# A change to a kernel

A Trainium2 kernel in raw Bass. Each change is traced through the code before it is run; then its result is given, and at the end why.

## The inputs

The reference program's inputs, by name, type and shape:

~~~text
x: float32 [16, 112, 112, 96]
L0_conv_qkv_w: float32 [96, 288]
L0_conv_qkv_b: float32 [288]
L0_conv_proj_w: float32 [96, 96]
L0_conv_proj_b: float32 [96]
L0_conv_rel_bias: float32 [169, 3]
L0_conv_ln1_g: float32 [96]
L0_conv_ln1_b: float32 [96]
L0_conv_ln2_g: float32 [96]
L0_conv_ln2_b: float32 [96]
L0_conv_fc1_w: float32 [96, 384]
L0_conv_fc1_b: float32 [384]
L0_conv_fc2_w: float32 [384, 96]
L0_conv_fc2_b: float32 [96]
L1_conv_dw_kernel: float32 [3, 3, 1, 96]
L1_conv_dw_bias: float32 [96]
L1_conv_pw_kernel: float32 [1, 1, 96, 96]
L1_conv_pw_bias: float32 [96]
L1_conv_gamma: float32 [96]
L1_conv_beta: float32 [96]
L1_conv_moving_mean: float32 [96]
L1_conv_moving_var: float32 [96]
~~~

## The kernel

This version passes the check below. Parts that the changes do not touch are left out, as marked.

~~~python
from contextlib import ExitStack
import numpy as np
import concourse.bass as bass
from concourse import mybir
ALU = mybir.AluOpType
ACT = mybir.ActivationFunctionType
F32 = mybir.dt.float32
AX_X = mybir.AxisListType.X
WS, SHIFT = 7, 3
NT = WS * WS
HW, C, HEADS = 112, 96, 3
HD = C // HEADS
NWIN = HW // WS
TOK = WS * HW
PT_ = WS * NWIN
HALF = TOK // 2
HID = 4 * C
MC = HID // 128
PAIRS = NWIN // 2
GROUPS = [(0, 3), (3, 3), (6, 2)]
HEAD_ORDER = ((0, 1, 2), (2, 0, 1))
HALVES = ((0, 4), (4, 3))
SCALE = float(HD) ** -0.5
LN_EPS, BN_EPS = 1e-4, 1e-3
MASKED = -100.0
MAP_W = HW + 2
AREA = 10
AREAS = 5
TOP_ROWS, LOW_ROWS = 5, 2
ACT_NORM = HALVES[0][1]
LOOP_FIRST = 6
BIAS_LOADS = NT + 1
KEYS = 4 * 16
UNROLL = 4
def swin_conv_kernel(nc, x, qkv_w, qkv_b, proj_w, proj_b, rel_bias_rt, ln1_g, ln1_b, ln2_g, ln2_b,
                     fc1_w, fc1_b, fc2_w, fc2_b, dw_kernel, dw_bias, pw_kernel, pw_bias, gamma, beta,
                     moving_mean, moving_var, eye, rolled_eye, mask, head_blocks, out):
    B = x.shape[0]
    NS = B * NWIN
    LOOPS = (NS - 3 - LOOP_FIRST) // UNROLL
    x_chunks = x.rearrange("b h (c j) f -> (b h c) (j f)", j=WS)
    out_rows = out.rearrange("b h w f -> (b h) w f")
    def nth(strip, tiles, tile):
        if isinstance(strip, int) and strip > NS - 1:
            return tiles * NS
        return tiles * strip + tile + 1
    def wait(eng, sem, count):
        if isinstance(count, int) and count <= 0:
            return
        eng.wait_ge(sem, count)
    def has(strip):
        return not isinstance(strip, int) or 0 <= strip < NS
    def start(value, most):
        if isinstance(value, int):
            return value
        return nc.s_assert_within(value, 0, most,
                                  skip_runtime_bounds_check_because="it follows from the strip's number")
    def steps(eng, step, first=-2):
        for t in range(first, LOOP_FIRST):
            step(t, t % UNROLL)
        with eng.Fori(0, LOOPS) as it:
            for u in range(UNROLL):
                step(it * UNROLL + (LOOP_FIRST + u), (LOOP_FIRST + u) % UNROLL)
        for t in range(LOOP_FIRST + UNROLL * LOOPS, NS + 4):
            step(t, t % UNROLL)
    def is_zero(value, period):
        return 1 - (value + period - 1) // period
    def area_of_strip(s):
        k = s % NWIN
        own = k % 2 + (k + 1) // NWIN + is_zero(s % (2 * NWIN), 2 * NWIN) * 3 \
            + is_zero((s + NWIN) % (2 * NWIN), 2 * NWIN) * 4
        return own * AREA
    def area_below_strip(s):
        k = (s + 1) % NWIN
        below = k % 2 + (k + 1) // NWIN + is_zero((s + 1) % (2 * NWIN), 2 * NWIN) * 4 \
            + is_zero((s + 1 + NWIN) % (2 * NWIN), 2 * NWIN) * 3
        return below * AREA
    with ExitStack() as ctx:
        def sb(name, *shape):
            return ctx.enter_context(nc.sbuf_tensor(name, list(shape), F32))
        def sem(name):
            return ctx.enter_context(nc.semaphore(name))
        ident = sb("ident", 128, 128)
        roll = sb("roll", PT_, PT_)
        heads = sb("heads", 128, 4, C)
        table = sb("table", 128, 2, PAIRS * HEADS, NT)
        wqkv = sb("wqkv", C, 2 * C + 4 * HD)
        wproj = sb("wproj", C + 1, C)
        w1 = sb("w1", C, HID)
        w2 = sb("w2", 128, MC, C)
        wpw = sb("wpw", C + 1, C)
        taps = sb("taps", C, 9)
        cols = sb("cols", C, 8)
        bqkv = sb("bqkv", C, 3)
        bfc1 = sb("bfc1", 128, MC)
        minus_half = sb("minus_half", 128, WS)
        table_load = sb("table_load", 1, 2)
        x_in = sb("x_in", PT_, 4, WS, C)
        xn = sb("xn", PT_, WS, C)
        x1 = sb("x1", PT_, WS, C)
        x1n = sb("x1n", PT_, WS, C)
        o_tile = sb("o_tile", HW, 2, WS, C)
        xT = sb("xT", C, NWIN, 64)
        qT = sb("qT", C, TOK + 16)
        kT = sb("kT", C, TOK)
        kbd = sb("kbd", C, HEADS + 1, TOK)
        prob = sb("prob", 128, PAIRS * HEADS, 64)
        vbd = sb("vbd", 128, 2, NWIN * C)
        probT = sb("probT", 128, 4, 3, 128)
        attnT = sb("attnT", C + 1, NT, NWIN)
        x1T = sb("x1T", C, TOK)
        hT = sb("hT", 128, MC, TOK)
        acc = sb("acc", C + 1, 2, WS, HW)
        ymap = sb("ymap", C, AREAS * AREA, MAP_W)
        smax = sb("smax", 128, PAIRS * HEADS)
        ssum = sb("ssum", 128, PAIRS * HEADS)
        srec = sb("srec", 128, PAIRS * HEADS)
        ln = [{name: sb(f"{name}{i}", PT_, *shape) for name, shape in
               (("stats", (WS, 6)), ("sum", (WS,)), ("diff", (WS,)), ("dev", (WS,)), ("between", (WS,)),
                ("within", (WS,)), ("minus_mean", (WS,)), ("var_eps", (WS,)), ("rstd", (WS,)),
                ("offset", (WS,)))} for i in (1, 2)]
        bank = [ctx.enter_context(nc.psum_tensor(f"bank{i}", [128, 512], F32)) for i in range(8)]
        const_loaded, rows_loaded = sem("const_loaded"), sem("rows_loaded")
        bias_loaded, row_moved = sem("bias_loaded"), sem("row_moved")
        pool_cleared, dve_set, pe_set, pool_set = sem("pool_cleared"), sem("dve_set"), sem("pe_set"), sem("pool_set")
        dve_cleared, row_step = sem("dve_cleared"), sem("row_step")
        x_loaded = [sem(f"x_loaded{i}") for i in range(4)]
        out_stored = [sem(f"out_stored{i}") for i in range(2)]
# ... lines 129 to 147 left out
        xn_rest, x1n_rest = sem("xn_rest"), sem("x1n_rest")
        bias0 = hT[:, 0, 0:HEADS * NT]
        maskt = hT[:, 1, 0:4 * NT].rearrange("p (a b m) -> p a b m", a=2, b=2)
        pw_raw = hT[0:C, 2, 0:C]
# ... lines 152 to 163 left out
        def _(sp):
# ... lines 165 to 172 left out
            ] + [(cols[:, i:i + 1], v.rearrange("(f u) -> f u", u=1))
                 for i, v in enumerate((ln1_g, ln1_b, ln2_g, ln2_b, fc2_b, dw_bias, gamma, moving_var))]
            for dst, src in const:
                sp.dma_start(dst, src).then_inc(const_loaded, 16)
            for dst, src in ((proj_b_row, proj_b), (pw_b_row, pw_bias), (beta_row, beta),
                             (mean_row, moving_mean)):
                sp.dma_start(dst, src.rearrange("(u f) -> u f", u=1)).then_inc(rows_loaded, 16)
            def load(t, phase):
                s = t + 3
                if not has(s):
                    return
                slot = (phase + 3) % UNROLL
                wait(sp, x1_ready, nth(t - 1, 2, 1))
                image, k = s // NWIN, s % NWIN
                first = (image * HW + k * WS + SHIFT) * NWIN
                wrapped = (image * HW + (k + 1) % NWIN * WS) * NWIN
                top = (WS - SHIFT) * NWIN
                dst = x_in[:, slot].rearrange("p j f -> p (j f)")
                sp.dma_start(dst[0:top], x_chunks[bass.ds(start(first, B * HW * NWIN - top), top)]).then_inc(x_loaded[slot], 16)
                sp.dma_start(dst[top:PT_], x_chunks[bass.ds(start(wrapped, B * HW * NWIN - (PT_ - top)), PT_ - top)]).then_inc(x_loaded[slot], 16)
            def spread_keys(t):
                if not has(t + 1):
                    return
                wait(sp, s_psum, nth(t, 3, 2))
                wait(sp, k_copied, nth(t + 1, 2, 1))
                for h, part in ((0, 1), (1, 2), (2, 0), (2, 3)):
                    hp = slice(h * HD, (h + 1) * HD)
                    sp.dma_start(kbd[hp, part, :], kT[hp, :]).then_inc(k_ready, 16)
            def store(t, phase):
                i = t - 4
                if not has(i):
                    return
                slot = phase % 2
                wait(sp, out_ready, nth(i, 2, 1))
                image, k = i // NWIN, (i + 1) % NWIN
                top = image * HW + k * WS + 2
                low = image * HW + (k + 1) % NWIN * WS
                for row, at, n in ((top, 0, TOP_ROWS), (low, TOP_ROWS, LOW_ROWS)):
                    sp.dma_start(out_rows[bass.ds(start(row, B * HW - n), n)].rearrange("r w f -> w r f"),
                                 o_tile[:, slot, at:at + n]).then_inc(out_stored[slot], 16)
            def step(t, phase):
                load(t, phase)
                spread_keys(t)
                store(t, phase)
            load(-3, 1)
            load(-2, 2)
            sp.wait_ge(dve_set, 6)
            sp.dma_start(wproj[C:C + 1], proj_row).then_inc(row_moved, 16)
            sp.wait_ge(dve_set, 11)
            sp.dma_start(wpw[C:C + 1], pw_row).then_inc(row_moved, 16)
            sp.wait_ge(pool_cleared, 1)
            side = 2 * WS - 1
            for jx in range(WS):
                for ry in range(WS):
                    n = jx * WS + ry
                    src = rel_bias_rt[:, WS - 1 - jx:side - jx, WS - 1 - ry:side - ry]
                    sp.dma_start(bias0[n:n + 1], src).then_inc(bias_loaded, 16)
            sp.wait_ge(bias_loaded, 16 * NT)
            sp.dma_start(bias0[64:64 + NT], bias0[0:NT]).then_inc(bias_loaded, 16)
            sp.wait_ge(dve_cleared, 1)
            steps(sp, step, first=-1)
            stores = [(NS + 1) // 2, NS // 2]
            sp.wait_ge(out_stored[1], 32 * stores[0])
            sp.wait_ge(out_stored[0], 32 * stores[1])
        @block.tensor
        def _(pe):
            pe.wait_ge(const_loaded, 16 * 20)
            pe.wait_ge(rows_loaded, 16 * 4)
            for i in range(3):
                pe.matmul(bank[0][0:C, i:i + 1], qkv_raw[:, i * C:(i + 1) * C], cols[:, 1:2], start=True, stop=True)
            for m in range(MC):
                pe.matmul(bank[1][:, m:m + 1], w1_raw[:, m * 128:(m + 1) * 128], cols[:, 3:4], start=True, stop=True)
            pe.matmul(bank[2][0:1, 0:C], cols[:, 5:6], pw_raw, start=True, stop=True).then_inc(pe_set, 1)
            pe.wait_ge(dve_set, 3)
            pe.matmul(bank[3][0:1, 0:C], bqkv[:, 2:3], wproj[0:C], start=True, stop=True).then_inc(pe_set, 1)
            pe.wait_ge(dve_set, 10)
            pe.matmul(bank[4][0:C, 0:C], ones, bn_diag, start=True, stop=True).then_inc(pe_set, 1)
            pe.wait_ge(dve_set, 12)
            pe.wait_ge(row_moved, 32)
            pe.wait_ge(pool_cleared, 2)
            pe.wait_ge(dve_cleared, 1)
            def scores(t):
                if not has(t):
                    return
                wait(pe, q_ready, nth(t, 2, 1))
                wait(pe, k_ready, KEYS * nth(t, 1, 0))
                for g, (first, n) in enumerate(GROUPS):
                    if g == 0:
                        wait(pe, xt_ready, nth(t + 1, 2, 1))
                    elif g == 1:
                        wait(pe, y_ready, nth(t - 2, 2, 1))
                    else:
                        wait(pe, ymap_ready, nth(t - 2, 2, 1))
                    for p in range(n):
                        for side in range(2):
                            w = 2 * (first + p) + side
                            mm = pe.matmul(bank[g][64 * side:64 * side + 64, p * HEADS * NT:(p + 1) * HEADS * NT],
                                           qT[:, w * NT:w * NT + 64],
                                           kbd[:, 1 - (first + p) % 2:4 - (first + p) % 2, w * NT:(w + 1) * NT],
                                           start=True, stop=True)
                    mm.then_inc(s_psum, 1)
            def queries_keys(t):
                if not has(t + 1):
                    return
                wait(pe, xt_ready, nth(t + 1, 2, 1))
                for u in range(2):
                    if u == 0:
                        wait(pe, pt_ready, nth(t - 1, 4, 1))
                    else:
                        wait(pe, ymap_ready, nth(t - 2, 2, 0))
                    pe.matmul(bank[3 + u][0:C, 0:HALF], wqkv[:, 0:C], xT[:, 8 * u:8 * u + 8, 0:NT],
                              start=True, stop=True).then_inc(q_psum, 1)
                for u in range(2):
                    if u == 0:
                        wait(pe, x1_ready, nth(t - 1, 2, 0))
                    else:
                        wait(pe, o_ready, nth(t - 1, 3, 1))
                    pe.matmul(bank[5 + u][0:C, 0:HALF], wqkv[:, C:2 * C], xT[:, 8 * u:8 * u + 8, 0:NT],
                              start=True, stop=True).then_inc(k_psum, 1)
            def values(t, tiles):
                if not has(t + 1):
                    return
                for i in tiles:
                    wait(pe, s_biased, nth(t, 3, i + 1))
                    for j in range(8):
                        for side in range(2):
                            rhs = wqkv[:, 2 * C + side * 2 * HD:2 * C + (side + 1) * 2 * HD]
                            mm = pe.matmul(bank[1 + i][64 * side:64 * side + 64, j * 2 * HD:(j + 1) * 2 * HD],
                                           xT[:, 8 * i + j], rhs, start=True, stop=True)
                    mm.then_inc(v_psum, 1)
            def turn_x1(t):
                if not has(t - 1):
                    return
                for i, (js, b) in enumerate(((range(4, 7), 0), (range(0, 4), 7))):
                    if i == 0:
                        wait(pe, x1n_rest, nth(t - 1, 1, 0))
                        wait(pe, s_biased, nth(t, 3, 0))
                    else:
                        wait(pe, x1n_ready, nth(t - 1, 1, 0))
                        wait(pe, x1_ready, nth(t - 1, 2, 1))
                    for a, j in enumerate(js):
                        mm = pe.transpose(bank[b][0:C, a * PT_:(a + 1) * PT_], x1n[:, j, :], ident[0:PT_, 0:PT_])
                    mm.then_inc(x1t_psum, 1)
            def hidden(t, half):
                if not has(t - 1):
                    return
                for i in range(MC * half, MC * (half + 1)):
                    m = i % MC
                    first, n = ((0, 4), (4, 3))[half]
# ... lines 322 to 329 left out
                    pe.matmul(bank[5 + i % 3][:, 0:n * PT_], w1[:, m * 128:(m + 1) * 128],
                              x1T[:, first * PT_:(first + n) * PT_], start=True, stop=True).then_inc(h_psum, 1)
            def second_layer(t):
                if not has(t - 1):
                    return
                for half, (first, n) in enumerate(((0, 4), (4, 3))):
# ... lines 336 to 341 left out
                    for a in range(n):
                        j = first + a
                        for m in range(MC):
                            mm = pe.matmul(bank[half][0:PT_, a * C:(a + 1) * C], hT[:, m, j * PT_:(j + 1) * PT_],
                                           w2[:, m, :], start=(m == 0), stop=(m == MC - 1))
                    mm.then_inc(y_psum, 1)
            def turn_probs(t, d):
                wait(pe, p_ready, nth(t, 3, (2 * d + 1) // 3))
# ... lines 350 to 357 left out
                for i, slot in enumerate((0, 4, 2)):
                    mm = pe.transpose(b[:, i * 128:(i + 1) * 128], prob[:, 6 * d + slot:6 * d + slot + 2, :], ident[:])
                mm.then_inc(pt_psum, 1)
            def weigh_values(t, phase, d):
                if d == 0:
# ... lines 363 to 370 left out
                for j in range(4):
                    w = 4 * d + j
                    at = (w % 8) * NT
                    side = 64 * (j % 2)
                    for h in range(HEADS):
                        mm = pe.matmul(b[h * HD:(h + 1) * HD, at:at + NT], v[:, w * C + h * HD:w * C + (h + 1) * HD],
                                       probT[:, d, j // 2 if h < 2 else 2, side:side + NT], start=True, stop=True)
                if d > 0:
                    mm.then_inc(o_psum, 1)
            def turn_x(t, i):
                if not has(t + 2):
# ... lines 382 to 389 left out
                for a, j in enumerate(js):
                    mm = pe.transpose(bank[b][0:C, a * PT_:(a + 1) * PT_], xn[:, j, :], perm)
                mm.then_inc(xt_psum, 1)
            def pointwise(t, phase):
                if not has(t - 4):
# ... lines 395 to 397 left out
                for i, ((first, n), b) in enumerate(zip(HALVES, (3, 4))):
# ... lines 399 to 401 left out
                    for a in range(n):
                        mm = pe.matmul(bank[b][0:HW, a * C:(a + 1) * C], acc[:, phase % 2, first + a, :], wpw[:],
                                       start=True, stop=True)
                    mm.then_inc(pw_psum, 1)
            def turn_y(t):
                if not has(t - 1):
                    return
                for i, (first, n, b) in enumerate(((0, 4, 4), (4, 3, 2))):
                    wait(pe, y_ready, nth(t - 1, 2, i))
                    wait(pe, pt_ready, nth(t, 4, i + 2))
                    if i == 0:
                        wait(pe, out_ready, nth(t - 4, 2, 1))
                    for a in range(n):
                        mm = pe.transpose(bank[b][0:C, a * PT_:(a + 1) * PT_], x1[:, first + a, :],
                                          ident[0:PT_, 0:PT_])
                    mm.then_inc(yt_psum, 1)
            def project(t):
                if not has(t):
                    return
                wait(pe, o_ready, nth(t, 3, 2))
                for i, (first, n, b) in enumerate(((0, 4, 5), (4, 3, 7))):
                    if i == 1:
                        wait(pe, xt_ready, nth(t + 2, 2, 0))
                    for a in range(n):
                        j = first + a
                        col = j - SHIFT if j >= SHIFT else j - SHIFT + WS
                        mm = pe.matmul(bank[b][0:PT_, a * C:(a + 1) * C],
                                       attnT[:, col * WS:(col + 1) * WS, :], wproj[:],
                                       start=True, stop=True)
                    mm.then_inc(proj_psum, 1)
            def step(t, phase):
                scores(t)
# ... lines 434 to 438 left out
                hidden(t, 1)
                pointwise(t, phase)
                second_layer(t)
                turn_x(t, 0)
                if has(t):
                    for d in range(3):
                        turn_probs(t, d)
                turn_x(t, 1)
                if has(t):
                    weigh_values(t, phase, 0)
                    turn_probs(t, 3)
                    for d in range(1, 4):
                        weigh_values(t, phase, d)
                turn_y(t)
                project(t)
            steps(pe, step)
        @block.scalar
        def _(act):
            act.wait_ge(dve_set, 12)
            act.wait_ge(pool_cleared, 2)
            act.wait_ge(dve_cleared, 1)
            def exps(t, g):
                if not has(t):
                    return
                first, n = GROUPS[g]
                wait(act, shifted, nth(t, 3, g))
                p = prob[:, HEADS * first:HEADS * (first + n), 0:NT]
                act.activation(p, p, ACT.Exp).then_inc(exp_done, 1)
            def queries(t):
                if not has(t + 1):
                    return
                wait(act, s_psum, nth(t, 3, 2))
                for u in range(2):
                    wait(act, q_psum, nth(t + 1, 2, u))
                    act.activation(qT[:, u * HALF:(u + 1) * HALF], bank[3 + u][0:C, 0:HALF], ACT.Identity,
                                   bias=bqkv[:, 0:1], scale=SCALE).then_inc(q_ready, 1)
            def keys(t):
                if not has(t + 1):
                    return
                wait(act, k_ready, KEYS * nth(t, 1, 0))
                for u in range(2):
                    wait(act, k_psum, nth(t + 1, 2, u))
                    act.activation(kT[:, u * HALF:(u + 1) * HALF], bank[5 + u][0:C, 0:HALF], ACT.Identity,
                                   bias=bqkv[:, 1:2]).then_inc(k_copied, 1)
            def outputs(t, phase):
                if not has(t - 4):
                    return
                slot = phase % 2
                wait(act, out_stored[slot], 32 * ((t - 4) // 2))
                for i, ((first, n), b) in enumerate(zip(HALVES, (3, 4))):
                    wait(act, pw_psum, nth(t - 4, 2, i))
                    act.copy(o_tile[:, slot, first:first + n],
                             bank[b][0:HW, 0:n * C].rearrange("p (r f) -> p r f", r=n)).then_inc(out_ready, 1)
            def normalise(which, s, dst, src, ready):
                b = ln[which]
                wait(act, scale_ready[which], nth(s, 1, 0))
                for j in range(ACT_NORM):
                    last = act.activation(dst[:, j], src[:, j], ACT.Identity, bias=b["offset"][:, j:j + 1],
                                          scale=b["rstd"][:, j:j + 1])
                last.then_inc(ready, 1)
            def x1_turned(t):
                if not has(t - 1):
                    return
                wait(act, h_psum, nth(t - 2, 6, 5))
                for i, (first, n, b) in enumerate(((4, 3, 0), (0, 4, 7))):
                    wait(act, x1t_psum, nth(t - 1, 2, i))
                    act.copy(x1T[:, first * PT_:(first + n) * PT_], bank[b][0:C, 0:n * PT_]).then_inc(x1t_ready, 1)
            def gelus(t):
                if not has(t - 1):
                    return
                act.activation(table_load[:, 1:2], table_load[:, 0:1], ACT.Gelu_apprx_tanh)
                wait(act, y_psum, nth(t - 2, 2, 1))
                for i in range(2 * MC):
                    half, m = i // MC, i % MC
                    first, n = ((0, 4), (4, 3))[half]
                    wait(act, h_psum, nth(t - 1, 6, i))
                    act.activation(hT[:, m, first * PT_:(first + n) * PT_], bank[5 + i % 3][:, 0:n * PT_],
                                   ACT.Gelu_apprx_tanh, bias=bfc1[:, m:m + 1]).then_inc(h_ready, 1)
            def probs_turned(t, tiles):
                if not has(t):
                    return
                wait(act, o_psum, nth(t - 1, 3, 2))
                for d in tiles:
                    wait(act, pt_psum, nth(t, 4, d))
                    act.copy(probT[:, d].rearrange("p i n -> p (i n)"), bank[(2, 3, 4, 2)[d]][:, 0:384])\
                        .then_inc(pt_ready, 1)
            def attention_out(t):
                if not has(t):
                    return
                wait(act, proj_psum, nth(t - 1, 2, 1))
                far = (WS - SHIFT) * WS
                dst = attnT[0:C].rearrange("p n w -> p w n")
                for u, (first, n, b) in enumerate(((0, 8, 5), (8, 4, 6), (12, 4, 7))):
                    wait(act, o_psum, nth(t, 3, u))
                    at = (first % 8) * NT
                    src = bank[b][0:C, at:at + n * NT].rearrange("p (w n) -> p w n", w=n)
                    act.copy(dst[:, first:first + n, 0:far], src[:, :, 0:far])
                    inner = min(n, NWIN - 1 - first)
                    last = act.copy(dst[:, first + 1:first + 1 + inner, far:], src[:, 0:inner, far:])
                    if inner < n:
                        last = act.copy(dst[:, 0, far:], src[:, inner, far:])
                    last.then_inc(o_ready, 1)
            def x_turned(t, i):
                if not has(t + 2):
                    return
                first, n, b = ((0, 4, 7), (4, 3, 0))[i]
                wait(act, v_psum, nth(t + 1, 2, 1))
                wait(act, xt_psum, nth(t + 2, 2, i))
                src = bank[b][0:C, 0:n * PT_].rearrange("p (n w) -> p n w", w=NWIN)
                dst = xT[:].rearrange("p w n -> p n w")[:, first * WS:(first + n) * WS, :]
                act.copy(dst, src).then_inc(xt_ready, 1)
            def into_map(t, phase):
                if not has(t - 1):
                    return
                s = t - 1
                wait(act, top_done, nth(t - 3, 9, 8))
                wait(act, low_done, nth(t - 3, 9, 8))
                area = area_of_strip(s)
                if phase == 0:
                    parts = [(0, 4, area + 2), (4, 3, area + 6 + (s % NWIN + 1) // NWIN)]
                else:
                    parts = [(0, 7, area + 2)]
                parts.append((5, 2, area_below_strip(s)))
                for i, ((first, n), b) in enumerate(zip(HALVES, (4, 2))):
                    wait(act, yt_psum, nth(s, 2, i))
                    src = bank[b][0:C, 0:n * PT_].rearrange("p (j r c) -> p j r c", j=n, r=WS)
                    for r0, nr, row in parts:
                        dst = ymap[:, bass.ds(start(row, AREAS * AREA - nr), nr), 1:1 + HW].rearrange("p r (c j) -> p j r c", j=WS)
                        last = act.activation(dst[:, first:first + n], src[:, :, r0:r0 + nr, :], ACT.Relu,
                                              bias=cols[:, 4:5])
                    last.then_inc(ymap_ready, 1)
            def step(t, phase):
                queries(t)
# ... lines 572 to 575 left out
                x1_turned(t)
                gelus(t)
                for g in range(3):
                    exps(t, g)
                if has(t + 2):
                    wait(act, xt_psum, nth(t + 1, 2, 1))
                    normalise(0, t + 2, xn, x_in[:, (phase + 2) % UNROLL], xn_ready)
                outputs(t, phase)
                probs_turned(t, range(0, 3))
                x_turned(t, 0)
                probs_turned(t, range(3, 4))
                x_turned(t, 1)
                attention_out(t)
                into_map(t, phase)
            steps(act, step)
        @block.vector
        def _(dve):
            dve.memset(attnT[C:C + 1], 1.0)
            dve.memset(acc[C:C + 1], 1.0)
            dve.memset(ones, 1.0).then_inc(dve_set, 1)
            dve.memset(xT[:], 0.0)
            dve.memset(kbd[:], 0.0)
            dve.memset(ymap[:], 0.0).then_inc(dve_cleared, 1)
            dve.wait_ge(const_loaded, 16 * 20)
            dve.wait_ge(rows_loaded, 16 * 4)
            dve.wait_ge(pe_set, 1)
            dve.tensor_tensor(bfc1[:], bank[1][:, 0:MC], bfc1[:], ALU.add).then_inc(dve_set, 1)
            dve.tensor_tensor(bqkv[:], bank[0][0:C, 0:3], bqkv[:], ALU.add).then_inc(dve_set, 1)
            dve.wait_ge(dve_set, 3)
            dve.tensor_scalar(bqkv[:, 0:1], bqkv[:, 0:1], SCALE, None, ALU.mult).then_inc(dve_set, 1)
            dve.tensor_scalar(wqkv[:, 0:2 * C], qkv_raw[:, 0:2 * C], cols[:, 0:1], None, ALU.mult)
            raw_heads = qkv_raw[:, 2 * C:3 * C].rearrange("p (h f) -> p h f", h=HEADS)
            v_heads = wqkv[:, 2 * C:].rearrange("p (h f) -> p h f", h=4)
            dve.tensor_scalar(v_heads[:, 0:2], raw_heads[:, 0:3:2], cols[:, 0:1], None, ALU.mult)
            dve.tensor_scalar(v_heads[:, 2:4], raw_heads[:, 1:3], cols[:, 0:1], None, ALU.mult)\
                .then_inc(dve_set, 1)
            dve.wait_ge(pe_set, 2)
            dve.tensor_tensor(proj_row, bank[3][0:1, 0:C], proj_b_row, ALU.add).then_inc(dve_set, 1)
            dve.tensor_scalar(w1[:], w1_raw, cols[:, 2:3], None, ALU.mult).then_inc(dve_set, 1)
            dve.tensor_scalar(var_eps, cols[:, 7:8], BN_EPS, None, ALU.add).then_inc(dve_set, 1)
            dve.wait_ge(pool_set, 1)
            dve.tensor_tensor(bn_factor, inv_std, cols[:, 6:7], ALU.mult).then_inc(dve_set, 1)
            dve.wait_ge(dve_set, 9)
            dve.tensor_scalar(bn_diag, ident[0:C, 0:C], bn_factor, None, ALU.mult).then_inc(dve_set, 1)
            dve.tensor_tensor(row_a, bank[2][0:1, 0:C], pw_b_row, ALU.add).then_inc(row_step, 1)
            dve.wait_ge(row_step, 1)
            dve.tensor_tensor(row_b, row_a, mean_row, ALU.subtract).then_inc(row_step, 1)
            dve.wait_ge(row_step, 2)
            dve.wait_ge(pe_set, 3)
            dve.tensor_tensor(row_a, row_b, bank[4][0:1, 0:C], ALU.mult).then_inc(row_step, 1)
            dve.wait_ge(row_step, 3)
            dve.tensor_tensor(pw_row, row_a, beta_row, ALU.add).then_inc(dve_set, 1)
            dve.tensor_tensor(wpw[0:C], bank[4][0:C, 0:C], pw_raw, ALU.mult).then_inc(dve_set, 1)
            dve.wait_ge(dve_set, 12)
            dve.wait_ge(dve_cleared, 1)
            dve.wait_ge(pool_cleared, 2)
            dve.wait_ge(row_moved, 32)
            def build_table():
                dve.wait_ge(bias_loaded, 16 * BIAS_LOADS)
                slots = table[:].rearrange("p l (q h) m -> p l q h m", h=HEADS)
                for last_strip in range(2):
                    for pairs, last_pair in ((range(0, PAIRS, 2), 0), (range(1, PAIRS - 2, 2), 0),
                                             (range(PAIRS - 1, PAIRS), 1)):
                        n = len(pairs)
                        m = maskt[:, last_strip, last_pair].unsqueeze(1).broadcast_to([128, n, NT])
                        for i, h in enumerate(HEAD_ORDER[pairs[0] % 2]):
                            b = bias0[:, h * NT:(h + 1) * NT].unsqueeze(1).broadcast_to([128, n, NT])
                            last = dve.tensor_tensor(slots[:, last_strip, pairs[0]:pairs[-1] + 1:2, i], b, m, ALU.add)
                last.then_inc(dve_set, 1)
                dve.wait_ge(dve_set, 13)
            def add_bias(t, phase, g):
                if not has(t):
                    return
                first, n = GROUPS[g]
                if g == 0:
                    wait(dve, pt_psum, nth(t - 1, 4, 3))
                wait(dve, s_psum, nth(t, 3, g))
                which = (t % NWIN + 1) // NWIN if phase == UNROLL - 1 else 0
                bias = (table[:, which] if isinstance(which, int) else table[:, bass.ds(start(which, 1), 1)].squeeze(1))
                dst = prob[:, HEADS * first:HEADS * (first + n), 0:NT]
                dve.tensor_tensor(dst,
                                  bank[g][:, 0:n * HEADS * NT].rearrange("p (a m) -> p a m", m=NT),
                                  bias[:, HEADS * first:HEADS * (first + n)],
                                  ALU.add).then_inc(s_biased, 1)
            def find_max(t, g):
                if not has(t):
                    return
                first, n = GROUPS[g]
                at = slice(HEADS * first, HEADS * (first + n))
                wait(dve, s_biased, nth(t, 3, g))
                dve.tensor_reduce(smax[:, at], prob[:, at, 0:NT], AX_X, ALU.max).then_inc(max_ready, 1)
            def add_up(t, g):
                if not has(t):
                    return
                first, n = GROUPS[g]
                at = slice(HEADS * first, HEADS * (first + n))
                wait(dve, exp_done, nth(t, 3, g))
                p = prob[:, HEADS * first:HEADS * (first + n), 0:NT]
                dve.tensor_reduce(ssum[:, at], p, AX_X, ALU.add).then_inc(sum_done, 1)
                wait(dve, sum_done, nth(t, 3, g))
                dve.reciprocal(srec[:, at], ssum[:, at]).then_inc(rec_ready, 1)
            def tap(t, phase, i):
# ... lines 678 to 681 left out
                top = area_below_strip(c) + 1 + dy
                low = top + TOP_ROWS + ((c + 1) % NWIN + 1) // NWIN
                if i == 0:
                    wait(dve, ymap_ready, nth(c + 1, 2, 1))
                    wait(dve, pw_psum, nth(t - 5, 2, 1))
                for row, at, n, done in ((top, 0, TOP_ROWS, top_done), (low, TOP_ROWS, LOW_ROWS, low_done)):
                    src = ymap[:, bass.ds(start(row, AREAS * AREA - n), n), dx:dx + HW]
                    dst = acc[0:C, (phase + 1) % 2, at:at + n, :]
                    if i == 0:
                        dve.tensor_scalar(dst, src, taps[:, 0:1], None, ALU.mult).then_inc(done, 1)
                    else:
                        wait(dve, done, nth(c, 9, i - 1))
                        dve.scalar_tensor_tensor(out=dst, in0=src, scalar=taps[:, i:i + 1], in1=dst,
                                                 op0=ALU.mult, op1=ALU.add).then_inc(done, 1)
            def values(t, phase, i):
                if not has(t + 1):
                    return
                wait(dve, o_psum, nth(t - 1, 3, 2))
                wait(dve, v_psum, nth(t + 1, 2, i))
                src = bank[1 + i][:].rearrange("p (g w h f) -> p g w h f", g=2, w=4, h=2)
                dst = vbd[:, (phase + 1) % 2, 8 * i * C:8 * (i + 1) * C].rearrange(
                    "p (g w h f) -> p g w h f", g=2, w=4, h=HEADS)
                dve.tensor_tensor(dst[:, :, :, 0:2].rearrange("p g w h f -> p (g w) h f"),
                                  src[:, :, :, 0].rearrange("p g w f -> p (g w) f").unsqueeze(2).broadcast_to([128, 8, 2, HD]),
                                  heads[:, 0, 0:2 * HD].rearrange("p (h f) -> p h f", h=2).unsqueeze(1).broadcast_to([128, 8, 2, HD]),
                                  ALU.mult)
                dve.tensor_tensor(dst[:, :, :, 2], src[:, :, :, 1],
                                  heads[:, :, 2 * HD:].unsqueeze(1).broadcast_to([128, 2, 4, HD]),
                                  ALU.mult).then_inc(v_ready, 1)
            def norm_stats(which, s, src, eps):
                b = ln[which]
                for j in range(WS):
                    last = dve.bn_stats(b["stats"][:, j], src[:, j])
                last.then_inc(stats_done[which], 1)
                st = b["stats"]
                wait(dve, stats_done[which], nth(s, 1, 0))
# ... lines 718 to 729 left out
            def norm_x(t, phase):
                if not has(t + 2):
                    return
                slot = (phase + 2) % UNROLL
                wait(dve, xn_ready, nth(t + 1, 1, 0))
                wait(dve, xn_rest, nth(t + 1, 1, 0))
                wait(dve, x_loaded[slot], 32 * ((t + 2) // UNROLL + 1))
                norm_stats(0, t + 2, x_in[:, slot], LN_EPS)
            def add_x1(t):
                if not has(t - 1):
                    return
                wait(dve, x1n_ready, nth(t - 1, 1, 0))
                wait(dve, x1n_rest, nth(t - 1, 1, 0))
                wait(dve, x1_ready, nth(t - 1, 2, 1))
                for i, (first, n) in enumerate(((0, 4), (4, 3))):
                    wait(dve, y_psum, nth(t - 1, 2, i))
                    js = slice(first, first + n)
                    dve.tensor_tensor(x1[:, js], bank[i][0:PT_, 0:n * C].rearrange("p (j f) -> p j f", j=n),
                                      x1[:, js], ALU.add).then_inc(y_ready, 1)
            def add_x(t, phase):
                if not has(t):
                    return
                wait(dve, yt_psum, nth(t - 1, 2, 1))
                for i, (first, n, b) in enumerate(((0, 4, 5), (4, 3, 7))):
                    wait(dve, proj_psum, nth(t, 2, i))
                    js = slice(first, first + n)
                    dve.tensor_tensor(x1[:, js], bank[b][0:PT_, 0:n * C].rearrange("p (j f) -> p j f", j=n),
                                      x_in[:, phase, js], ALU.add).then_inc(x1_ready, 1)
                wait(dve, x1_ready, nth(t, 2, 1))
                norm_stats(1, t, x1, LN_EPS)
# ... lines 760 to 766 left out
                values(t, phase, 0)
                tap(t, phase, 2)
                values(t, phase, 1)
                norm_x(t, phase)
                if isinstance(t, int) and t == -1:
                    build_table()
                tap(t, phase, 3)
                tap(t, phase, 4)
                for g in range(3):
                    add_up(t, g)
                add_x1(t)
                for i in range(5, 9):
                    tap(t, phase, i)
                add_x(t, phase)
            steps(dve, step)
        @block.gpsimd
        def _(pool):
            pool.memset(bias0, 0.0).then_inc(pool_cleared, 1)
            pool.memset(minus_half[:], -0.5)
            pool.memset(table_load[:], 0.0)
            pool.memset(qT[:, TOK:], 0.0)
            pool.memset(prob[:], 0.0).then_inc(pool_cleared, 1)
            pool.wait_ge(pool_cleared, 2)
            pool.wait_ge(dve_set, 8)
            pool.tensor_tensor(inv_std, var_eps, minus_half[0:C, 0:1], ALU.pow).then_inc(pool_set, 1)
            def shift(t, g):
                if not has(t):
                    return
                first, n = GROUPS[g]
                wait(pool, max_ready, nth(t, 3, g))
                p = prob[:, HEADS * first:HEADS * (first + n), 0:NT]
                m = smax[:, HEADS * first:HEADS * (first + n)].unsqueeze(2).broadcast_to([128, HEADS * n, NT])
                pool.tensor_tensor(p, p, m, ALU.subtract).then_inc(shifted, 1)
            def divide(t, g):
                if not has(t):
                    return
                first, n = GROUPS[g]
                wait(pool, rec_ready, nth(t, 3, g))
                p = prob[:, HEADS * first:HEADS * (first + n), 0:NT]
                r = srec[:, HEADS * first:HEADS * (first + n)].unsqueeze(2).broadcast_to([128, HEADS * n, NT])
                pool.tensor_tensor(p, p, r, ALU.mult).then_inc(p_ready, 1)
            def root(which, s, dst, src, done):
                b = ln[which]
                wait(pool, ln_ready[which], nth(s, 1, 0))
                pool.tensor_tensor(b["rstd"][:], b["var_eps"][:], minus_half[0:PT_], ALU.pow)\
                    .then_inc(rstd_done[which], 1)
                wait(pool, rstd_done[which], nth(s, 1, 0))
                pool.tensor_tensor(b["offset"][:], b["minus_mean"][:], b["rstd"][:], ALU.mult)\
                    .then_inc(scale_ready[which], 1)
                for j in range(ACT_NORM, WS):
                    last = pool.tensor_scalar(dst[:, j], src[:, j], b["minus_mean"][:, j:j + 1],
                                              b["rstd"][:, j:j + 1], ALU.add, ALU.mult)
                last.then_inc(done, 1)
            def step(t, phase):
                if has(t - 1):
                    wait(pool, x1t_psum, nth(t - 2, 2, 1))
                    root(1, t - 1, x1n, x1, x1n_rest)
                shift(t, 0)
                shift(t, 1)
                shift(t, 2)
                if has(t + 2):
                    wait(pool, xt_psum, nth(t + 1, 2, 1))
                    root(0, t + 2, xn, x_in[:, (phase + 2) % UNROLL], xn_rest)
                for g in range(3):
                    divide(t, g)
            steps(pool, step)
_F = "float32"
_BLOCK = "L0_conv_"
_CONV = "L1_conv_"
_INS = ([_BLOCK + n for n in ("qkv_w", "qkv_b", "proj_w", "proj_b", "rel_bias", "ln1_g", "ln1_b", "ln2_g", "ln2_b",
                              "fc1_w", "fc1_b", "fc2_w", "fc2_b")]
        + [_CONV + n for n in ("dw_kernel", "dw_bias", "pw_kernel", "pw_bias", "gamma", "beta", "moving_mean",
                               "moving_var")])
def constants():
    eye = np.eye(128, dtype=_F)
    rolled = np.zeros((PT_, PT_), _F)
    for r in range(WS):
        for w in range(NWIN):
            rolled[r * NWIN + (w + 1) % NWIN, r * NWIN + w] = 1.0
    col, row = np.arange(NT) // WS, np.arange(NT) % WS
    far_col, far_row = col >= WS - SHIFT, row >= WS - SHIFT
    apart_col = far_col[:, None] != far_col[None, :]
    apart_row = far_row[:, None] != far_row[None, :]
    mask = np.zeros((128, 2, 2, NT), _F)
    for last_strip in range(2):
        for last_pair in range(2):
            for side in range(2):
                apart = (apart_row if last_strip else np.zeros_like(apart_row)) | (
                    apart_col if last_pair and side else np.zeros_like(apart_col))
                mask[64 * side:64 * side + NT, last_strip, last_pair] = np.where(apart, MASKED, 0.0)
    blocks = np.zeros((128, 4, C), _F)
    blocks[0:64, :, 0:HD] = 1.0
    blocks[64:128, :, HD:2 * HD] = 1.0
    blocks[0:64, 0:2, 2 * HD:] = 1.0
    blocks[64:128, 2:4, 2 * HD:] = 1.0
    return {"eye": eye, "rolled_eye": rolled, "mask": mask, "head_blocks": blocks}
def kernel(**inputs):
    import concourse.bacc as bacc
    from concourse.bass_utils import run_bass_kernel_spmd
    nc = bacc.Bacc("TRN2", target_bir_lowering=False, num_devices=1)
    arrays, args = {}, []
    def give(name, a):
        a = np.ascontiguousarray(a)
        arrays[name] = a
        args.append(nc.dram_tensor(name, a.shape, mybir.dt.from_np(a.dtype), kind="ExternalInput").ap())
    give("in_x", inputs["x"])
    for name in _INS:
        a = np.asarray(inputs[name])
        if name.endswith("rel_bias"):
            side = 2 * WS - 1
            a = a.reshape(side, side, HEADS)[::-1, ::-1].transpose(2, 1, 0)
        elif name.endswith("qkv_b"):
            a = a.reshape(3, C).T
        elif name.endswith("fc1_b"):
            a = a.reshape(MC, 128).T
        elif name.endswith("dw_kernel"):
            a = a.reshape(9, C).T
        give("in_" + name, a)
    for name, a in constants().items():
        give("const_" + name, a)
    shape = tuple(inputs["x"].shape)
    args.append(nc.dram_tensor("out_0", shape, F32, kind="ExternalOutput").ap())
    swin_conv_kernel(nc, *args)
    r = run_bass_kernel_spmd(nc, [arrays], core_ids=[0])
    return r.results[0]["out_0"]
~~~

## The check

Each version is built for the chip and then run in the instruction-level simulator with its race detector on. The run must end, and the outputs must be finite and agree with the reference within bounds. A version can fail by a data race, a semaphore race, a deadlock, NaN or inf, wrong values, a read of memory that it has not written, or a refusal by the build. The simulator fills memory that was never written with NaN and refuses most reads of bytes that still belong to an earlier tile.

## Change 1, to the kernel above

~~~diff
--- before.py
+++ after.py
@@ -100,8 +100,8 @@
         x1 = sb("x1", PT_, WS, C)
         x1n = sb("x1n", PT_, WS, C)
         o_tile = sb("o_tile", HW, 2, WS, C)
-        xT = sb("xT", C, NWIN, 64)
-        qT = sb("qT", C, TOK + 16)
+        xT = sb("xT", C, TOK)
+        qT = sb("qT", C, TOK)
         kT = sb("kT", C, TOK)
         kbd = sb("kbd", C, HEADS + 1, TOK)
         prob = sb("prob", 128, PAIRS * HEADS, 64)
@@ -266,8 +266,8 @@
                     for p in range(n):
                         for side in range(2):
                             w = 2 * (first + p) + side
-                            mm = pe.matmul(bank[g][64 * side:64 * side + 64, p * HEADS * NT:(p + 1) * HEADS * NT],
-                                           qT[:, w * NT:w * NT + 64],
+                            mm = pe.matmul(bank[g][64 * side:64 * side + NT, p * HEADS * NT:(p + 1) * HEADS * NT],
+                                           qT[:, w * NT:(w + 1) * NT],
                                            kbd[:, 1 - (first + p) % 2:4 - (first + p) % 2, w * NT:(w + 1) * NT],
                                            start=True, stop=True)
                     mm.then_inc(s_psum, 1)
@@ -280,14 +280,14 @@
                         wait(pe, pt_ready, nth(t - 1, 4, 1))
                     else:
                         wait(pe, ymap_ready, nth(t - 2, 2, 0))
-                    pe.matmul(bank[3 + u][0:C, 0:HALF], wqkv[:, 0:C], xT[:, 8 * u:8 * u + 8, 0:NT],
+                    pe.matmul(bank[3 + u][0:C, 0:HALF], wqkv[:, 0:C], xT[:, u * HALF:(u + 1) * HALF],
                               start=True, stop=True).then_inc(q_psum, 1)
                 for u in range(2):
                     if u == 0:
                         wait(pe, x1_ready, nth(t - 1, 2, 0))
                     else:
                         wait(pe, o_ready, nth(t - 1, 3, 1))
-                    pe.matmul(bank[5 + u][0:C, 0:HALF], wqkv[:, C:2 * C], xT[:, 8 * u:8 * u + 8, 0:NT],
+                    pe.matmul(bank[5 + u][0:C, 0:HALF], wqkv[:, C:2 * C], xT[:, u * HALF:(u + 1) * HALF],
                               start=True, stop=True).then_inc(k_psum, 1)
             def values(t, tiles):
                 if not has(t + 1):
@@ -297,8 +297,8 @@
                     for j in range(8):
                         for side in range(2):
                             rhs = wqkv[:, 2 * C + side * 2 * HD:2 * C + (side + 1) * 2 * HD]
-                            mm = pe.matmul(bank[1 + i][64 * side:64 * side + 64, j * 2 * HD:(j + 1) * 2 * HD],
-                                           xT[:, 8 * i + j], rhs, start=True, stop=True)
+                            mm = pe.matmul(bank[1 + i][64 * side:64 * side + NT, j * 2 * HD:(j + 1) * 2 * HD],
+                                           xT[:, (8 * i + j) * NT:(8 * i + j + 1) * NT], rhs, start=True, stop=True)
                     mm.then_inc(v_psum, 1)
             def turn_x1(t):
                 if not has(t - 1):
@@ -545,7 +545,7 @@
                 wait(act, v_psum, nth(t + 1, 2, 1))
                 wait(act, xt_psum, nth(t + 2, 2, i))
                 src = bank[b][0:C, 0:n * PT_].rearrange("p (n w) -> p n w", w=NWIN)
-                dst = xT[:].rearrange("p w n -> p n w")[:, first * WS:(first + n) * WS, :]
+                dst = xT[:].rearrange("p (w n) -> p n w", w=NWIN)[:, first * WS:(first + n) * WS, :]
                 act.copy(dst, src).then_inc(xt_ready, 1)
             def into_map(t, phase):
                 if not has(t - 1):
@@ -593,7 +593,8 @@
             dve.memset(attnT[C:C + 1], 1.0)
             dve.memset(acc[C:C + 1], 1.0)
             dve.memset(ones, 1.0).then_inc(dve_set, 1)
-            dve.memset(xT[:], 0.0)
+            for b in range(3):
+                dve.memset(bank[b][:], 0.0)
             dve.memset(kbd[:], 0.0)
             dve.memset(ymap[:], 0.0).then_inc(dve_cleared, 1)
             dve.wait_ge(const_loaded, 16 * 20)
@@ -784,7 +785,6 @@
             pool.memset(bias0, 0.0).then_inc(pool_cleared, 1)
             pool.memset(minus_half[:], -0.5)
             pool.memset(table_load[:], 0.0)
-            pool.memset(qT[:, TOK:], 0.0)
             pool.memset(prob[:], 0.0).then_inc(pool_cleared, 1)
             pool.wait_ge(pool_cleared, 2)
             pool.wait_ge(dve_set, 8)
~~~

### Trace

1. The diff, hunk by hunk.
 - SBUF: `xT` goes from [96,16,64] to [96,784]; `qT` loses its 16 spare columns.
 - `scores`: output partitions per side go from 64 to 49, stationary `qT[:, w*NT:(w+1)*NT]`; banks 0 to 2.
 - `queries_keys`: moving operand becomes `xT[:, u*HALF:(u+1)*HALF]`; banks 3, 4, 5, 6.
 - `values`: output partitions go from 64 to 49, stationary is 49 columns of `xT`; banks 1 and 2.
 - `x_turned`: the view of `xT` becomes `"p (w n) -> p n w"` with w=16.
 - DVE setup: `dve.memset(xT[:], 0.0)` is replaced by memsets of `bank[0]`, `bank[1]`, `bank[2]`, all 128 partitions by 512 columns.
 - Pool setup: `pool.memset(qT[:, TOK:], 0.0)` is removed.

2. Is everything read from the smaller `xT` written? TOK = 7*112 = 784 = 16*49. `x_turned` i=0 writes n 0..27 and i=1 writes n 28..48, each for all 16 windows, so all 784 columns are filled. Window w sits at w*49. `values` with i=1, j=7 reads (15*49):(16*49) = 735:784, within bounds. `queries_keys` reads 0:392 and 392:784, the same tokens in the same order as windows 0..7 and 8..15 before. It waits `xt_ready` for strip t+1, tile 1, and ACT's second copy supplies that increment. No zero padding of `xT` is left to read, so removing its memset leaves no hole.

3. Is everything read from `qT` written? `queries` writes 0:392 and 392:784. `scores` at w=0 reads 0:49, at w=7 343:392, at w=15 735:784. The old w=15 read reached 799, hence the removed Pool memset. Pool's second `pool_cleared` increment rides on the `prob` memset, which remains, so no wait loses its increment.

4. Shapes of the narrowed matmuls. Scores: stationary [96,49], moving [96,3,49], output [49,147] at partition 0 or 64, columns up to 441 of 512. Values: stationary [96,49], moving [96,64], output [49,64], columns up to 512. The start partitions 0 and 64 are legal column tiles, and each output fits in one bank. Every one is `start=True` with no accumulation behind it, so has_written bits set on partitions 49..63 change nothing here.

5. What do the consumers find in partitions 49..63 and 113..127? `add_bias` reads `bank[g][:, 0:n*HEADS*NT]`, all 128 partitions, and `values` on DVE reads `bank[1 + i][:]` whole. Matmuls no longer write those rows, so the new memsets supply them once. Later, other users of the banks leave stale numbers there: `turn_x1` and the second `turn_x` in bank 0, `second_layer` in banks 0 and 1, `turn_y` and the probability transposes in bank 2. Those are finite activations or probabilities.

6. Could those stale rows reach a result? For scores, `find_max`, the subtraction, `Exp` and the sum work per partition row, so a stale row yields a finite softmax of its own. `turn_probs` transposes rows into columns, and `weigh_values` uses only `side:side + NT`, dropping columns 49..63 and 113..127. For values, the stale `vbd` rows meet `probT` partitions that come from `prob` columns 49..63. `pool.memset(prob[:], 0.0)` cleared those, and all writers touch `0:NT` only. The product is finite times 0. The stale rows do no harm provided they are finite from the start, which is the memsets' purpose.

7. Who else touches banks 0 to 2 during setup? PE's block begins:
 `pe.wait_ge(const_loaded, 16 * 20)`, `pe.wait_ge(rows_loaded, 16 * 4)`, then
 `pe.matmul(bank[0][0:C, i:i + 1], qkv_raw[...], cols[:, 1:2], ...)` for i = 0, 1, 2,
 `pe.matmul(bank[1][:, m:m + 1], w1_raw[...], cols[:, 3:4], ...)` for m = 0, 1, 2, and
 `pe.matmul(bank[2][0:1, 0:C], cols[:, 5:6], pw_raw, ...)`, the last with `pe_set`.
 MC = 384/128 = 3. These write columns 0..2 of bank 0, columns 0..2 of bank 1, and row 0, columns 0..95 of bank 2. All lie inside the new memsets.

8. Does anything order the memsets before those matmuls? The only two waits in front of them are on `const_loaded` and `rows_loaded`. Both are raised by SP's DMAs. The printed SP code issues those in plain loops with no wait on `dve_set` or `dve_cleared` (lines 165 to 172 are left out; what is seen around them is the list of load pairs). SP's first printed DVE wait is `sp.wait_ge(dve_set, 6)`, after the loads.

9. Does one of PE's DVE waits cover it? PE's first is `pe.wait_ge(dve_set, 3)`, after all seven matmuls. `pe.wait_ge(dve_cleared, 1)`, the increment that follows the new memsets, comes last in PE's setup. It protects the step loop's writes to banks 0 to 2 but not the setup matmuls.

10. Does the reverse order hold? DVE's memsets come before its own `wait_ge(const_loaded, ...)` and `wait_ge(pe_set, 1)`, so DVE does not wait for PE either. PE's write and DVE's write to the same bytes in three banks are concurrent by every printed semaphore. The Trainium skill's architecture page states that engines run in parallel unless a semaphore stands between them.

11. What would the overlap do? If a memset landed after the matmuls, the folded biases read by `dve.tensor_tensor(bfc1[:], bank[1][:, 0:MC], ...)` and from `bank[0][0:C, 0:3]` would be zeros. In time the memsets probably end first: before them DVE clears 784 + 1568 elements plus `ones`, about 2.5 µs, then three times 512 elements, about 1.6 µs, while 24 loads are issued. That is timing and not an order. The Trainium skill's PSUM page also says that a TensorE write and a VectorE access to one bank and quadrant together raise a collision rather than being arbitrated.

12. Was the removed memset in the same danger? The old target, `xT`, is first touched by ACT after `act.wait_ge(dve_cleared, 1)`, and PE reads it after its own wait on that semaphore. `kbd` and `ymap` are alike. The banks differ, because PE uses them earlier in setup. The new memset therefore took over a slot whose signal is too late for its new target.

13. Remaining legality. A VectorE memset of fp32 into PSUM is a 4-byte write and allowed, and [128,512] is one bank. No new semaphore or count is introduced. Space shrinks.

14. Weighing. The steady state is sound: stale PSUM rows stay finite and are multiplied by zeros or dropped. The fault is in setup: `dve.memset(bank[b][:], 0.0)` for b = 0, 1, 2 and PE's first seven matmuls write the same PSUM with nothing between them. It exists on every schedule for a detector that goes by ordering; wrong biases would need an unlucky one. The expected result is a data race report on bank 0, 1 or 2, before the first strip. The remaining doubt is a detector that sees only accesses overlapping in time, or an unseen wait in the left-out SP lines.

Verdict before the run: it fails with a data race (chance of passing: 9 in 100).

### Result

The version failed with a data race.

~~~text
PsumBankConflict: PSUM bank conflict (core 0): PE WRITE(bank0) and the earlier DVE WRITE(bank0) both use PSUM bank 0, partitions 0-31, and nothing orders them: the earlier instruction is DVE instruction #4 and engine PE is only synchronized with DVE instructions through #0.
Prior Instruction I-6531 : DVE Memset out=[dt.float32@bank0_set:[[512, 128], [1, 512]]] mode=Const constant=0 
Current Instruction I-637 :  PE Matmult wait:S[rows_loaded]>=64 out=[dt.float32@bank0_set:[[512, 96], [1, 1]]] in=[dt.float32@cols_set+1:[[8, 96], [1, 1]], dt.float32@hT_set+1664:[[2352, 96], [1, 96]]] start_tensor_calc=True stop_tensor_calc=True tile_size=(128, 128) tile_position=(0, 0) 
~~~

## Trying a fix

Steps 7 to 10 found this: DVE #4 is the `bank[0]` memset, I-637 the first setup matmul, and "through #0" means PE has waited for nothing of DVE. Banks 1 and 2 share it. PE must await `dve_cleared` before all seven matmuls; that signal follows every memset.

~~~diff
--- before.py
+++ after.py
@@ -239,4 +239,5 @@
             pe.wait_ge(const_loaded, 16 * 20)
             pe.wait_ge(rows_loaded, 16 * 4)
+            pe.wait_ge(dve_cleared, 1)
             for i in range(3):
                 pe.matmul(bank[0][0:C, i:i + 1], qkv_raw[:, i * C:(i + 1) * C], cols[:, 1:2], start=True, stop=True)
~~~

All three bank memsets precede the `ymap` memset that raises `dve_cleared`, and DVE reaches it without any wait, so no cycle arises. The seven matmuls then come after the memsets, and `pe_set` carries the order back to DVE's reads. No count changes; the later wait merely becomes redundant. The remaining risk is a steady-state fault hidden so far, such as an objection to the 49-row outputs or to the stale rows, which the trace found finite. Chance of passing: 90 in 100.

The patched version passed the check.

The pass bears out the cause and leaves the stale rows 49 to 63 and 113 to 127 without a report; the patched version was not run on a chip. The patch cures the fault but adds more order than needed: the matmuls also wait for the `kbd` and `ymap` clears. Moving the bank memsets ahead of the `ones` memset and waiting for `dve_set` 1 would be narrower, though untested.

## Why change 1 failed

The rule, from the message, is that two engines' accesses to one bank and quadrant need an order. In the passing kernel that slot cleared `xT`, which the later `dve_cleared` waits protected.

A chip can be harmed. The Trainium skill's page "PSUM — Partial Sum Buffer" says simultaneous accesses raise `PSUM_COLLISION` and mostly drop the VectorE write; a late memset would also erase the matmul results that DVE adds into the biases. Whether the two meet in time was not run.

The trace in hindsight. Steps 7 to 10 decided it, and they hold.

Step 8 leaned on left-out SP lines. The message settles that doubt, and it settles the doubt in step 14 about a detector that sees only accesses overlapping in time. Step 5 leaned on partly left-out users of the banks. The patched version keeps the 49-row design whole and passes, so the check accepts the finite stale rows there.

To carry over. When an initial clear is retargeted to PSUM banks, look for the earliest use of those banks by another engine, setup matmuls included, and check that the clear and that use are ordered, for example by a wait on the clear's semaphore that stands before that use and not merely before the main loop.
